# A change to a kernel

A Trainium2 kernel in raw Bass. Each change is traced through the code before it is run; then its result is given, and at the end why.

## The inputs

From the reference program:

~~~python
kernel_name = 'mk_flamingo_gated_d2_seqx_r8_0a5cc0'
~~~

The reference program's inputs, by name, type and shape:

~~~text
x: float32 [16, 64, 512]
ctx_4096: float32 [16, 64, 512]
mask_BxSxS2_ff0: float32 [16, 64, 64]
g_xattn: float32 [2]
g_ffn: float32 [2]
L0_xattn_wq: float32 [512, 4096]
L0_xattn_wk: float32 [512, 1024]
L0_xattn_wv: float32 [512, 1024]
L0_xattn_wo: float32 [4096, 512]
L0_ffn_Wg: float32 [1376, 512]
L0_ffn_Wu: float32 [1376, 512]
L0_ffn_Wd: float32 [512, 1376]
L1_xattn_Wq: float32 [64, 64]
L1_xattn_bq: float32 [64]
L1_xattn_Wk: float32 [64, 64]
L1_xattn_bk: float32 [64]
L1_xattn_Wv: float32 [64, 64]
L1_xattn_bv: float32 [64]
L1_ffn_W_base: float32 [512, 512]
L1_ffn_b_base: float32 [512]
L1_ffn_lora_A: float32 [16, 8, 512]
L1_ffn_lora_B: float32 [16, 512, 8]
L1_ffn_router_W: float32 [16, 512]
L1_ffn_router_b: float32 [16]
L1_ffn_domain_prior: float32 [16]
L1_ffn_active: int32 [4]
~~~

## The kernel

This version passes the check below. Parts that the changes do not touch are left out, as marked.

~~~python
from contextlib import ExitStack
import numpy as np
import concourse.bass as bass
from concourse import mybir
ALU = mybir.AluOpType
ACT = mybir.ActivationFunctionType
F32 = mybir.dt.float32
F32R = mybir.dt.float32r
BF16 = mybir.dt.bfloat16
I32 = mybir.dt.int32
AX_X = mybir.AxisListType.X
P = 128
B, S, D = 16, 64, 512
NT = B * S // P
DC = D // P
HQ, HKV, DH = 32, 8, 128
# ... lines 17 to 21 left out
FT = -(-F // P)
FL = F - (FT - 1) * P
FGROUPS = [(0, 512), (512, 512), (1024, F - 1024)]
NFG = len(FGROUPS)
AREA = 2 * DC * B * S + 6 * DC * DH + 2 * DC * B * S
assert 2 * FT * D <= AREA - 2 * DC * B * S
def f32(ap):
    return ap.bitcast(F32)
# ... lines 30 to 37 left out
class Ctx:
    def __init__(self, nc, stack):
        self.nc, self.stack = nc, stack
    def sb(self, name, shape, dt=F32, stack=None):
        return (stack or self.stack).enter_context(self.nc.sbuf_tensor(name, shape, dt))
    def ps(self, name, shape, dt=F32, stack=None):
        return (stack or self.stack).enter_context(self.nc.psum_tensor(name, shape, dt))
    def sem(self, name):
        return self.stack.enter_context(self.nc.semaphore(name))
# ... lines 47 to 50 left out
def attention_block(cx, K, x_dram, ctx_dram, mask_dram, wq_dram, wk_dram, wv_dram, wo_dram, trig_dram,
                    ffn_dram):
    nc = cx.nc
    with ExitStack() as st:
        def sb(name, shape, dt=F32):
            return cx.sb(name, shape, dt, st)
# ... lines 57 to 91 left out
        sem = cx.sem
# ... lines 93 to 120 left out
        s_av = sem("s_av")
# ... lines 122 to 204 left out
        def _(pe):
# ... lines 206 to 219 left out
            def item(G, pos, part):
# ... lines 221 to 232 left out
                if kind in "kv":
                    hf, w = ITEMS[pos][1], int(kind == "v")
                    wh, wl, ah, al = wkv_hi[w], wkv_lo[w], ctxT_hi, ctxT_lo
                    cols = slice(0, DH)
                else:
# ... lines 238 to 240 left out
                    cols = slice(h * DH, (h + 1) * DH)
# ... lines 242 to 302 left out
            def slot(g, last, jp, u, U, items):
# ... lines 304 to 318 left out
                for tl in range(2):
                    for par in range(2):
                        rows = slice(par * S, (par + 1) * S)
                        mm = pe.matmul(av[par][:, tl * P:(tl + 1) * P], v_nat[rows, 2 * u + tl, :],
                                       probT[rows, tl, :], start=True, stop=True)
                mm.then_inc(s_av, 1)
# ... lines 325 to 333 left out
        def _(act):
            def wq_piece(par, nth, c):
                if c == 0:
                    act.wait_ge(s_wq_in[par], 16 * (nth + 1))
                act.copy(wq_hi[par][:, c, :], wq_raw[:, par, c, :]).then_inc(s_wq_hi, 1)
            def wo_piece(par, nth, c):
                if c == 0:
                    act.wait_ge(s_wo_in[par], 16 * (nth + 1))
                h, cols = c // 2, slice((c % 2) * 256, (c % 2 + 1) * 256)
                act.copy(wo_hi[par][:, h, cols], wo_raw[:, par, h, cols]).then_inc(s_wo_hi, 1)
            def wkv_piece(G, which):
                act.wait_ge(s_wkv_in, 32 * (G + 1))
                act.copy(wkv_hi[which][:, :, :], wkv_raw[which][:, :, :]).then_inc(s_wkv_hi, 1)
# ... lines 347 to 352 left out
            def evacuate(G, pos):
                bankp, stream = proj[pos % 2], NI * G + pos
                if ITEMS[pos][0] == "v":
                    act.wait_ge(s_proj, stream + 1)
                    act.copy(vT[:, :], bankp[:, :]).then_inc(s_proj_read, 1)
                else:
# ... lines 359 to 364 left out
                    act.copy(rope_swap[64:128, rp, :], bankp[0:64, :]).then_inc(s_proj_read, 1)
# ... lines 366 to 399 left out
            def body(g, last):
                for jp, u, U, items in slots(g, last):
# ... lines 402 to 410 left out
                    act.wait_ge(s_av, U + 1)
# ... lines 412 to 429 left out
        def _(dve):
            def lo_tile(n):
# ... lines 432 to 434 left out
                dve.tensor_tensor(out=lo[:, :, t * P:(t + 1) * P],
                                  in0=bank[4 + n % 4][:, :].rearrange("p (c t) -> p c t", c=DC),
                                  in1=f32(hi[:, :, t * P:(t + 1) * P]), op=ALU.subtract).then_inc(s_tr_lo, 1)
# ... lines 438 to 449 left out
            def normalise_tiles(tiles):
                for t in tiles:
                    if t >= 2:
                        dve.wait_ge(s_tr, NT + t - 1)
                    dve.tensor_scalar(xn[t % 2][:, :], K.x[:, t, :], meanvar[:, t, 0:1], rstd[:, t:t + 1],
                                      ALU.subtract, ALU.mult).then_inc(s_xn, 1)
# ... lines 456 to 459 left out
            def times_cos(G, pos):
# ... lines 461 to 464 left out
                dve.tensor_tensor(out=rope_cos[:, rp, :].rearrange("p (b s) -> p b s", s=S),
                                  in0=proj[pos % 2][:, :].rearrange("p (b s) -> p b s", s=S),
                                  in1=cos_b, op=ALU.mult).then_inc(s_cos, 1)
            def soft_first(U, u):
# ... lines 469 to 477 left out
                dve.tensor_tensor(out=pr, in0=pr, in1=row_max[:, u % 2, :].unsqueeze(2).to_broadcast([P, 4, S]),
                                  op=ALU.subtract).then_inc(s_soft, 1)
# ... lines 480 to 485 left out
            def accumulate(T, t, last_pair):
                dve.wait_ge(s_wo, T + 1)
                if last_pair:
                    dve.wait_ge(K.s_res, 2 * t + 2)
                    dve.scalar_tensor_tensor(out=K.x[:, t, :], in0=wo_ps[t % 2][:, :], scalar=K.gate[:, 0:1],
                                             in1=K.x[:, t, :], op0=ALU.mult, op1=ALU.add).then_inc(s_acc, 1)
# ... lines 492 to 507 left out
            dve.sem_inc(s_acc, 2)
# ... lines 509 to 512 left out
            def slot(g, last, jp, u, U, items):
# ... lines 514 to 520 left out
                for par in range(2):
                    dve.tensor_tensor(out=oT_lo[:, :, :, par, :],
                                      in0=av[par][:, 0:2 * P].rearrange("p (t h q) -> p t h q", t=2, h=2),
                                      in1=f32(oT_hi[:, :, :, par, :]), op=ALU.subtract).then_inc(s_oT_lo, 1)
# ... lines 525 to 537 left out
        def _(pool):
            def lo_piece(hi, lo, raw, s_hi, s_lo, value):
                pool.wait_ge(s_hi, value)
                pool.tensor_tensor(out=lo, in0=raw, in1=f32(hi), op=ALU.subtract).then_inc(s_lo, 1)
# ... lines 542 to 544 left out
            def wo_piece(par, j, c):
                h, cols = c // 2, slice((c % 2) * 256, (c % 2 + 1) * 256)
# ... lines 547 to 565 left out
            def rotate(G, pos):
# ... lines 567 to 569 left out
                pool.tensor_tensor(out=sw, in0=sw, in1=sin_b, op=ALU.mult).then_inc(s_rope, 1)
# ... lines 571 to 578 left out
            def add_gated(t):
                pool.wait_ge(s_acc, 2 + 2 * (4 * NPAIR - 2 * UNITS) + t + 1)
                pool.tensor_tensor(out=K.acc[:, t, :], in0=K.acc[:, t, :], in1=K.gate[:, 0:1].to_broadcast([P, D]),
                                   op=ALU.mult).then_inc(K.s_res, 1)
# ... lines 583 to 585 left out
            def normalise(U, u):
                pr = prob[u % 2][:, :, :, :].rearrange("p t b k -> p (t b) k")
                pool.wait_ge(s_soft, 5 * U + 5)
                pool.tensor_tensor(out=pr, in0=pr, in1=row_inv[:, u % 2, :].unsqueeze(2).to_broadcast([P, 4, S]),
                                   op=ALU.mult).then_inc(s_prob, 1)
# ... lines 591 to 622 left out
def ffn_weights(cx, K, W, load_next):
    nc = cx.nc
    with ExitStack() as tmp:
        def sb(name, shape, dt=F32):
            return cx.sb(name, shape, dt, tmp)
# ... lines 628 to 643 left out
        D_PIECES = [(r, lo, n) for r in range(DC) for lo, n in FGROUPS]
        NTILE = 2 * FT
        assert FT // 2 - 1 == DC
        def tiles(eng, step, per_pair=None):
            for w in range(2):
# ... lines 649 to 653 left out
                for r in range(FT - 3, FT):
                    b, rows = (w + r) % 2, P if r < FT - 1 else FL
# ... lines 656 to 659 left out
        with nc.Block() as block:
# ... lines 661 to 679 left out
            def _(dve):
                def scales(w, amax, scale, inv):
                    dve.tensor_scalar(scale, amax, 1.0 / W_QMAX, SCALE_MIN, ALU.mult, ALU.max).then_inc(s_scale, 1)
# ... lines 683 to 689 left out
                for s in (s_quant, s_T_dve):
                    dve.sem_inc(s, 2)
# ... lines 692 to 742 left out
            def _(act):
# ... lines 744 to 750 left out
                def shift_d(m):
                    r, lo, cols = D_PIECES[m]
                    shift(NTILE + m, m % 2, raw_d[:, r, lo:lo + cols], inv_d[:, r:r + 1], P, cols)
                act.sem_inc(s_shift, 2)
                act.sem_inc(s_S_sb, 2)
                act.sem_inc(s_T_act, 2)
                act.wait_ge(s_scale, 2)
                shift_w(0, 0, 0, P)
                def step(w, r, b, rows, nxt):
# ... lines 760 to 766 left out
                    act.copy(W.row[w][:, bass.ds(r * P, rows)], bankS[b][:, 0:rows]).then_inc(s_S_sb, 1)
                    if b == 1:
                        act.copy(W.T[w][:, :, bass.ds(r * P, rows)], bankT[b][:, 0:DC, 0:rows]).then_inc(s_T_act, 2)
                tiles(act, step)
                for m, (r, lo, cols) in enumerate(D_PIECES):
                    if m + 1 < len(D_PIECES):
                        shift_d(m + 1)
                    if m % NFG == 0:
                        act.wait_ge(s_T, NTILE + m + 3)
                        act.copy(W.row_d[:, r * P:(r + 1) * P], bankS[r % 2][:, 0:P]).then_inc(s_S_sb, 1)
            @block.tensor
            def _(pe):
                pe.wait_ge(K.s_ident, 3)
                pe.sem_inc(s_T, 2)
# ... lines 781 to 810 left out
def ffn_block(cx, K, W):
    nc = cx.nc
    with ExitStack() as st:
        def sb(name, shape, dt=F32):
            return cx.sb(name, shape, dt, st)
        def sb2(name, shape, dt=F32):
            return [sb(f"{name}{i}", shape, dt) for i in range(2)]
# ... lines 818 to 836 left out
        sem = cx.sem
# ... lines 838 to 866 left out
        with nc.Block() as block:
            @block.vector
            def _(dve):
                def front_scale(t, i):
                    v = NF * t
                    dve.tensor_scalar(xn[i][:, :], row(K.x, t), meanvar[:, bass.ds(t, 1), 0], rstd[:, bass.ds(t, 1)],
                                      ALU.subtract, ALU.mult).then_inc(s_front, 1)
# ... lines 874 to 890 left out
                def output(t, i):
                    dve.wait_ge(s_down, t + 1)
                    dve.wait_ge(s_add, t + 1)
                    dve.scalar_tensor_tensor(out=y[i][:, :], in0=down_ps[:, :], scalar=h_gate[i][:, :],
                                             in1=W.row_d[:, :], op0=ALU.mult, op1=ALU.mult).then_inc(s_out, 1)
# ... lines 896 to 907 left out
                dve.sem_inc(s_out, 1)
# ... lines 909 to 924 left out
            def _(pool):
                def make_h(t, i, n):
# ... lines 927 to 929 left out
                    pool.tensor_tensor(out=h[i][:, lo:lo + w], in0=gate[b][:, 0:w], in1=up[b][:, 0:w],
                                       op=ALU.mult).then_inc(s_h, 1)
                pool.sem_inc(s_add, 2)
# ... lines 933 to 947 left out
            def _(act):
# ... lines 949 to 952 left out
                def xT_copy(t, i):
                    act.wait_ge(s_xT, t + 1)
                    act.copy(xqT[i][:, :, :], xT_ps[:, 0:DC, :]).then_inc(s_xT_sb, 1)
# ... lines 956 to 959 left out
                def hT_copy(t, i):
# ... lines 961 to 963 left out
                    act.copy(hqT[i][0:FL, FT - 1, :], hT_ps[1][0:FL, FT - 9, :]).then_inc(s_hT_sb, 1)
# ... lines 965 to 968 left out
                def h_int(t, i):
                    act.wait_ge(s_h_shift, t + 1)
                    act.activation(hq[i][:, :], h_shift[:, :], ACT.Copy, bias=-MAGIC).then_inc(s_hq, 1)
                def x_int(t, i):
                    act.wait_ge(s_x_shift, t + 1)
                    act.activation(xq[i][:, :], x_shift[i][:, :], ACT.Copy, bias=-MAGIC).then_inc(s_xq, 1)
                act.sem_inc(s_hT_sb, 1)
# ... lines 976 to 1045 left out
                run_tiles(pe, body)
                h_transpose(NT - 1, 1)
                down(NT - 1, 1)
# ... lines 1049 to 1054 stand in the diff
class Raw1:
    pass
def block1_raw(cx, st):
    R = Raw1()
    def sb(name, shape, dt=F32):
        return cx.sb(name, shape, dt, st)
    R.qkv = [sb(f"l1_raw{i}", [S, S]) for i in range(3)]
    R.base = sb("l1_raw_base", [P, DC, D])
    R.a = sb("l1_raw_a", [P, D])
    R.b = sb("l1_raw_b", [P, DC, P])
    R.r = sb("l1_raw_r", [E_ALL, D])
    R.rb, R.prior = sb("l1_raw_rb", [E_ALL, 1]), sb("l1_raw_prior", [E_ALL, 1])
    R.act_i = sb("l1_act_i", [P, E_ACT], I32)
    R.s_in = cx.sem("s_l1_in")
    R.n_loads = 6 + 6 + E_ALL + 3 + 1
    return R
def load_block1(sp, W, R, a):
    def load(dst, src):
        sp.dma_start(dst, src).then_inc(R.s_in, 16)
# ... lines 1074 to 1079 left out
    for h in range(2):
        rows = slice(h * S, (h + 1) * S)
# ... lines 1082 to 1086 left out
    for i, name in enumerate(("L1_xattn_Wq", "L1_xattn_Wk", "L1_xattn_Wv")):
        load(R.qkv[i][:, :], a[name])
    load(R.act_i[:, :], a["L1_ffn_active"].partition_broadcast(P))
def block1_weights(cx, K, W, R, ctx_dram):
    nc = cx.nc
    with ExitStack() as tmp:
        def sb(name, shape, dt=F32):
            return cx.sb(name, shape, dt, tmp)
        spread = [sb(f"l1_spread{i}", [E_ALL, P]) for i in range(2)]
        act_f = sb("l1_act_f", [P, E_ACT])
        act_neg = sb("l1_act_neg", [P, E_ACT])
# ... lines 1098 to 1104 stand in the diff
        stats, var_eps = sb("l1_stats", [P, NT, 6]), sb("l1_var_eps", [P, NT])
        s_stat = cx.sem("s_l1_stat")
        ps = [cx.ps(f"l1w_ps{i}", [P, 512], F32, tmp) for i in range(8)]
        s_zero, s_in, n_loads = cx.sem("s_l1_zero"), R.s_in, R.n_loads
        s_iota, s_sel = cx.sem("s_l1_iota"), cx.sem("s_l1_sel")
        s_mm, s_ev, s_lo, s_ln = cx.sem("s_l1_mm"), cx.sem("s_l1_ev"), cx.sem("s_l1_lo"), cx.sem("s_l1_ln")
        with nc.Block() as block:
            @block.gpsimd
            def _(pool):
                for i in range(3):
                    pool.memset(W.qkv[i][:, :], 0.0).then_inc(s_zero, 1)
                pool.iota(rank_i[:, :], pattern=[[1, RANK]], base=0, channel_multiplier=0).then_inc(s_iota, 1)
# ... lines 1117 to 1125 left out
            def _(dve):
                dve.wait_ge(s_in, 16 * n_loads)
                dve.wait_ge(s_iota, 2)
                dve.tensor_copy(act_f[:, :], R.act_i[:, :]).then_inc(s_sel, 1)
                dve.tensor_copy(rank_f[:, :], rank_i[:, :]).then_inc(s_sel, 1)
                dve.tensor_copy(part_f[:, :], part_i[:, :]).then_inc(s_sel, 1)
                dve.wait_ge(s_sel, 3)
                dve.tensor_scalar(act_neg[:, :], act_f[:, :], 0.0, float(E_ALL), ALU.is_lt, ALU.mult
                                  ).then_inc(s_sel, 1)
                dve.wait_ge(s_sel, 4)
                dve.tensor_tensor(out=act_neg[:, :], in0=act_f[:, :], in1=act_neg[:, :], op=ALU.add
                                  ).then_inc(s_sel, 1)
                dve.wait_ge(s_sel, 5)
                dve.tensor_scalar(act_f[:, :], act_neg[:, :], 0.0, float(E_ALL - 1), ALU.max, ALU.min
                                  ).then_inc(s_sel, 1)
                dve.wait_ge(s_sel, 6)
                dve.tensor_scalar(sel_e[:, :], act_f[0:E_ALL, :], part_f[0:E_ALL, :], None, ALU.is_equal
                                  ).then_inc(s_sel, 1)
                dve.scalar_tensor_tensor(out=want[:, :, :], in0=act_f[:, :].unsqueeze(2).to_broadcast([P, E_ACT, RANK]),
# ... lines 1145 to 1152 stand in the diff
                dve.wait_ge(K.s_gate, 1)
                dve.tensor_scalar(W.base_row[:, :], W.base_row[:, :], K.gate[:, 3:4], None, ALU.mult
                                  ).then_inc(s_sel, 1)
# ... lines 1156 to 1163 left out
                for c in range(DC):
                    dve.wait_ge(s_ev, c + 1)
                    dve.tensor_tensor(out=W.base_lo[:, c, :], in0=ps[c][:, :], in1=f32(W.base_hi[:, c, :]),
                                      op=ALU.subtract).then_inc(s_lo, 1)
                dve.wait_ge(s_ev, DC + 1)
                dve.tensor_tensor(out=W.low_lo[:, :, :], in0=ps[4][:, 0:DC * NLOW].rearrange("p (c n) -> p c n", c=DC),
                                  in1=f32(W.low_hi[:, :, :]), op=ALU.subtract).then_inc(s_lo, 1)
# ... lines 1171 to 1176 stand in the diff
                pe.wait_ge(K.s_ident, 3)
                for c in range(DC):
                    for o in range(DC):
                        mm = pe.transpose(ps[c][:, o * P:(o + 1) * P], R.base[:, o, c * P:(c + 1) * P], K.ident[:, :])
# ... lines 1181 to 1187 stand in the diff
                for i in range(2):
                    mm = pe.matmul(ps[5][:, i * E_ACT:(i + 1) * E_ACT], spread[i][:, :], sel_e[:, :], start=True, stop=True)
                mm.then_inc(s_mm, 1)
                for c in range(DC):
                    mm = pe.transpose(ps[6][:, c * P:(c + 1) * P], R.b[:, c, :], K.ident[:, :])
                mm.then_inc(s_mm, 1)
                for i in range(3):
# ... lines 1195 to 1201 stand in the diff
                    act.wait_ge(s_mm, c + 1)
                    act.copy(W.base_hi[:, c, :], ps[c][:, :]).then_inc(s_ev, 1)
                act.wait_ge(s_mm, DC + 1)
                act.copy(W.low_hi[:, :, :], ps[4][:, 0:DC * NLOW].rearrange("p (c n) -> p c n", c=DC)).then_inc(s_ev, 1)
                act.wait_ge(s_mm, DC + 3)
                act.copy(bT[:, :], ps[6][:, :]).then_inc(s_ev, 1)
                act.wait_ge(s_mm, DC + 4)
                act.wait_ge(s_zero, 3)
                for i in range(3):
                    for h in range(2):
                        rows = slice(h * S, (h + 1) * S)
# ... lines 1213 to 1219 stand in the diff
        def sb(name, shape, dt=F32):
            return cx.sb(name, shape, dt, st)
        def sb2(name, shape, dt=F32):
            return [sb(f"{name}{i}", shape, dt) for i in range(2)]
        stats, meanvar = sb("b_stats", [P, NT, 6]), sb("b_meanvar", [P, NT, 2])
        var_eps, rstd = sb("b_var_eps", [P, NT]), sb("b_rstd", [P, NT])
# ... lines 1226 to 1232 stand in the diff
        e = [area.take(f"b_e{i}", [P, D]) for i in range(4)]
        eT = [area.take(f"b_eT{i}", [P, DC, D]) for i in range(2)]
        x3 = sb2("b_x3", [P, D])
        x3n = sb("b_x3n", [P, D])
        x3T_hi, x3T_lo = sb("b_x3T_hi", [P, DC, P], F32R), sb("b_x3T_lo", [P, DC, P], F32R)
        x3_stats, x3_mv, x3_ve, x3_rstd = sb("b_x3_stats", [P, 6]), sb("b_x3_mv", [P, 2]), sb("b_x3_ve", [P, 1]), sb("b_x3_rstd", [P, 1])
# ... lines 1239 to 1246 stand in the diff
        av_ps = cx.ps("av_ps", [P, D], F32, st)
        qkv_ps = cx.ps("qkv_ps", [P, D], F32, st)
        y_ps = cx.ps("y_ps", [P, D], F32, st)
        misc_ps = cx.ps("misc_ps", [P, D], F32, st)
        sem = cx.sem
        s_stat, s_rstd = sem("s_b_stat"), sem("s_b_rstd")
# ... lines 1253 to 1262 left out
        s_eT_sb = sem("s_b_eT_sb")
        s_av = sem("s_b_av")
        s_x3 = sem("s_b_x3")
        s_x3_rstd = sem("s_b_x3_rstd")
        s_x3T = sem("s_b_x3T")
        s_x3T_hi, s_x3T_lo = sem("s_b_x3T_hi"), sem("s_b_x3T_lo")
# ... lines 1269 to 1275 stand in the diff
        s_store = [sem(f"s_b_store{i}") for i in range(2)]
        def run_tiles(eng, body):
# ... lines 1278 to 1282 left out
        def qk_bank(t, which):
            return y_ps if which == 1 and isinstance(t, int) and t == 0 else qkv_ps
        def row(tensor, t):
            return tensor[:, bass.ds(t, 1), :].rearrange("p a d -> p (a d)")
        with nc.Block() as block:
            @block.tensor
            def _(pe):
                def q_or_k(t, i, which):
                    if which == 0:
                        pe.wait_ge(K.s_ctx_again, 16)
                    if not (isinstance(t, int) and t == 0):
                        pe.wait_ge(s_qkv_sb, 3 * t + which)
                    pe.matmul(qk_bank(t, which)[:, :], W.qkv[which][:, :], row(K.acc, t), start=True, stop=True
                              ).then_inc(s_qkv, 1)
                def v_item(t, i):
                    pe.wait_ge(s_qkv_sb, 3 * t + 2)
                    pe.wait_ge(s_xn, t + 1)
                    for c in range(DC):
                        mm = pe.matmul(qkv_ps[:, c * P:(c + 1) * P], xn[i][:, c * P:(c + 1) * P], W.qkv[2][:, :],
# ... lines 1302 to 1315 stand in the diff
                    pe.wait_ge(s_w, m + 1)
                    if not (isinstance(m, int) and m < 2):
                        pe.wait_ge(s_eT_sb, m - 1)
# ... lines 1319 to 1334 stand in the diff
                    pe.wait_ge(s_zT_sb, t + 1)
                    for c in range(DC):
                        mm = pe.transpose(misc_ps[:, c * P:(c + 1) * P], x3n[:, c * P:(c + 1) * P], K.ident[:, :])
                    mm.then_inc(s_x3T, 1)
                def base(t, i):
                    pe.wait_ge(s_x3T_lo, t + 1)
                    pe.wait_ge(s_res, t + 1)
                    for c in range(DC):
                        mm = mm3(pe, misc_ps[:, 0:NZ + E_ACT], x3T_hi[:, c, :], x3T_lo[:, c, :], W.low_hi[:, c, :],
                                 W.low_lo[:, c, :], c == 0, c == DC - 1)
                    mm.then_inc(s_y, 1)
                def base_part(chunks):
                    for c in chunks:
                        mm3(pe, y_ps[:, :], x3T_hi[:, c, :], x3T_lo[:, c, :], W.base_hi[:, c, :], W.base_lo[:, c, :],
# ... lines 1349 to 1355 stand in the diff
                    pe.matmul(y_ps[:, :], zT[:, :], W.low_b[:, :], start=False, stop=True).then_inc(s_lora, 1)
                def early(t, i):
# ... lines 1358 to 1360 left out
                def body(t, i, first, last):
                    for n in range(NB):
                        logits(t, i, n)
                        if not first and n == 7:
                            z_T(t - 1)
                        if n >= 2:
# ... lines 1367 to 1376 stand in the diff
                            if n == 2:
                                q_or_k(t + 1, 1 - i, 0)
                            if n == 4:
                                q_or_k(t + 1, 1 - i, 1)
                        if not first:
# ... lines 1382 to 1388 left out
                                base_part([2, 3])
                                lora(t - 1)
# ... lines 1391 to 1400 stand in the diff
                z_T(t)
                lora(t)
            @block.vector
            def _(dve):
# ... lines 1405 to 1413 left out
                def normalise(t, i):
                    dve.tensor_scalar(xn[i][:, :], row(K.x, t), meanvar[:, bass.ds(t, 1), 0], rstd[:, bass.ds(t, 1)],
                                      ALU.subtract, ALU.mult).then_inc(s_xn, 1)
                def lo_q(t, i):
                    dve.wait_ge(s_qk_hi, 2 * t + 1)
                    for par in range(2):
                        own, other = slice(par * S, (par + 1) * S), slice((1 - par) * S, (2 - par) * S)
                        op = dve.scalar_tensor_tensor(out=q_stack[i][par][other, :], in0=qkv_ps[own, :],
                                                      scalar=W.bias[own, 0:1], in1=f32(q_stack[i][par][own, :]),
                                                      op0=ALU.add, op1=ALU.subtract)
                    op.then_inc(s_qkv_sb, 1)
                def lo_k(t, i):
# ... lines 1426 to 1432 stand in the diff
                    dve.wait_ge(s_qkv, 3 * t + 3)
                    dve.tensor_tensor(out=v[i][:, :, :], in0=qkv_ps[:, :].rearrange("p (c n) -> p c n", c=DC),
                                      in1=W.bv_row[:, :].unsqueeze(1).to_broadcast([P, DC, P]), op=ALU.add
                                      ).then_inc(s_qkv_sb, 1)
                def row_max(t, n):
                    dve.wait_ge(s_r, NB * t + n + 1)
                    dve.tensor_reduce(out=neg_max[:, n:n + 1], in_=r_ps[n % 2][:, :], op=ALU.max, axis=AX_X, negate=True
                                      ).then_inc(s_max, 1)
                def reciprocal(t, n):
                    dve.wait_ge(s_e, NB * t + n + 1)
# ... lines 1443 to 1449 stand in the diff
                    dve.bn_stats(x3_stats[:, :], x3[i][:, :]).then_inc(s_x3, 1)
                    dve.wait_ge(s_x3, w + 2)
# ... lines 1452 to 1455 left out
                def x3_normalise(t, i):
                    dve.wait_ge(s_x3_rstd, t + 1)
                    dve.tensor_scalar(x3n[:, :], x3[i][:, :], x3_mv[:, 0:1], x3_rstd[:, :], ALU.subtract, ALU.mult
                                      ).then_inc(s_x3, 1)
                def x3_lo(t):
                    dve.wait_ge(s_x3T_hi, t + 1)
                    dve.tensor_tensor(out=x3T_lo[:, :, :], in0=misc_ps[:, :].rearrange("p (c n) -> p c n", c=DC),
                                      in1=f32(x3T_hi[:, :, :]), op=ALU.subtract).then_inc(s_x3T_lo, 1)
                def route(t):
                    w = 5 * t
                    dve.wait_ge(s_y, t + 1)
                    dve.tensor_tensor(out=logit[:, :], in0=misc_ps[:, NZ:NZ + E_ACT], in1=W.logit_row[:, :], op=ALU.add
                                      ).then_inc(s_z, 1)
                    dve.wait_ge(s_z, w + 1)
                    dve.tensor_reduce(out=neg_lmax[:, :], in_=logit[:, :], op=ALU.max, axis=AX_X, negate=True
                                      ).then_inc(s_z, 1)
                def route_end(t):
                    w = 5 * t
                    dve.wait_ge(s_alpha, t + 1)
                    dve.reciprocal(linv[:, :], lsum[:, :]).then_inc(s_z, 1)
# ... lines 1476 to 1484 stand in the diff
                    dve.wait_ge(s_store[i], 8 * t + (8 if i else 16))
# ... lines 1486 to 1491 stand in the diff
                normalise(0, 0)
                lo_k(0, 0)
                def body(t, i, first, last):
                    for n in range(NB):
# ... lines 1496 to 1498 left out
                        if not first:
# ... lines 1500 to 1512 left out
                        if n == 3 and not first:
                            x3_normalise(t - 1, 1 - i)
                        reciprocal(t, n)
                        if not first:
                            if n == 2:
                                residual(t - 1, 1 - i)
                            if n == 4:
                                x3_lo(t - 1)
# ... lines 1521 to 1526 stand in the diff
                residual(t, 1)
                x3_normalise(t, 1)
# ... lines 1529 to 1534 stand in the diff
                def hi_q(t, i):
                    act.wait_ge(s_qkv, 3 * t + 1)
                    for par in range(2):
                        own = slice(par * S, (par + 1) * S)
                        op = act.activation(q_stack[i][par][own, :], qkv_ps[own, :], ACT.Identity, bias=W.bias[own, 0:1])
                    op.then_inc(s_qk_hi, 1)
                def hi_k(t, i, par):
                    k_ps = qk_bank(t, 1)
                    act.wait_ge(s_qkv, 3 * t + 2)
                    own = slice(par * S, (par + 1) * S)
                    for rows in (own, slice((1 - par) * S, (2 - par) * S)):
                        op = act.activation(k_twice[i][par][rows, :], k_ps[own, :], ACT.Identity, bias=W.bias[own, 1:2])
                    if par == 1:
                        op.then_inc(s_qk_hi, 1)
                def exps(t, n):
                    m = NB * t + n
                    act.wait_ge(s_max, m + 1)
                    if not (isinstance(m, int) and m < 4):
                        act.wait_ge(s_eT, m - 3)
                    act.activation(e[n % 4][:, :], r_ps[n % 2][:, :], ACT.Exp, bias=neg_max[:, n:n + 1],
                                   accum_out=total[:, n:n + 1]).then_inc(s_e, 1)
# ... lines 1556 to 1563 stand in the diff
                    act.copy(x3T_hi[:, :, :], misc_ps[:, :].rearrange("p (c n) -> p c n", c=DC)).then_inc(s_x3T_hi, 1)
                def route_exp(t):
                    act.wait_ge(s_z, 5 * t + 2)
                    act.activation(logit[:, :], logit[:, :], ACT.Exp, bias=neg_lmax[:, :], accum_out=lsum[:, :]
# ... lines 1568 to 1575 stand in the diff
                def copy_before(t, n, first):
                    if n >= 2:
                        copy_T(t, n - 2)
                    elif not first:
                        copy_T(t - 1, NB + n - 2)
                def body(t, i, first, last):
                    for n in range(NB):
                        copy_before(t, n, first)
                        exps(t, n)
                        if not first:
# ... lines 1586 to 1598 left out
                copy_T(t, NB - 2)
                copy_T(t, NB - 1)
# ... lines 1601 to 1603 left out
            @block.gpsimd
            def _(pool):
                def std(part, steps):
# ... lines 1607 to 1612 stand in the diff
                    pool.wait_ge(s_inv, m + 1)
                    pool.tensor_tensor(out=e[n % 4][:, :], in0=e[n % 4][:, :],
                                       in1=inv_total[:, n:n + 1].to_broadcast([P, D]), op=ALU.mult).then_inc(s_w, 1)
# ... lines 1616 to 1642 left out
            def _(sp):
# ... lines 1644 to 1648 left out
                for i in range(2):
                    sp.sem_inc(s_store[i], 16)
# ... lines 1651 to 1657 left out
def setup_block(cx, K, gx_dram, gf_dram):
    nc = cx.nc
    K.x = cx.sb("x_res", [P, NT, D])
    K.acc = cx.sb("acc", [P, NT, D])
    K.area_base = nc.sbuf_base
    cx.sb("area", [P, AREA])
    first = Area(nc, K.area_base, 4 * AREA)
    K.raw = [first.take(f"w_raw{i}", [P, FT, D]) for i in range(2)]
    first.used = 4 * (AREA - 2 * DC * B * S)
    K.raw_d = first.take("w_raw_d", [P, DC, F])
    K.s_w_in = [cx.sem(f"s_w_in{i}") for i in range(3)]
    K.w_amax = cx.sb("w_amax", [P, 2, FT])
    K.s_w_amax = cx.sem("s_w_amax_g")
    K.meanvar, K.rstd = cx.sb("meanvar_ffn", [P, NT, 2]), cx.sb("f_rstd", [P, NT])
    K.s_res = cx.sem("s_res")
    K.ident = cx.sb("ident", [P, P])
    K.ident_b = cx.sb("ident_b", [P, P], BF16)
    K.minus_half = cx.sb("minus_half", [P, NT])
    K.log_eps = cx.sb("log_eps", [P, 1])
    K.s_ctx_again = cx.sem("s_ctx_again")
    K.gate = cx.sb("gate", [P, 4])
    K.s_ident = cx.sem("s_ident")
    K.s_gate_in = cx.sem("s_gate_in")
    K.s_gate = cx.sem("s_gate")
    with nc.Block() as block:
        @block.gpsimd
        def _(pool):
            pool.memset(K.ident[:, :], 0.0).then_inc(K.s_ident, 1)
# ... lines 1686 to 1691 left out
            pool.tensor_copy(K.ident_b[:, :], K.ident[:, :]).then_inc(K.s_ident, 1)
# ... lines 1693 to 1698 left out
def build(nc, a):
    with ExitStack() as stack:
        cx, K = Ctx(nc, stack), Keep()
# ... lines 1702 to 1705 left out
        with ExitStack() as st1:
            W1 = Keep()
            W1.qkv = [cx.sb(f"l1_qkv{i}", [P, P], F32, st1) for i in range(3)]
            W1.base_hi = cx.sb("l1_base_hi", [P, DC, D], F32R, st1)
# ... lines 1710 to 1716 stand in the diff
            W1.bv_row = cx.sb("l1_bv_row", [P, P], F32, st1)
            with ExitStack() as st:
                W = Keep()
# ... lines 1720 to 1723 left out
                with ExitStack() as raw:
                    raw1 = block1_raw(cx, raw)
                    ffn_weights(cx, K, W, lambda sp: load_block1(sp, W1, raw1, a))
# ... lines 1727 to 1748 left out
~~~

## The check

Each version is built for the chip and then run in the instruction-level simulator with its race detector on. The run must end, and the outputs must be finite and agree with the reference within bounds. A version can fail by a data race, a semaphore race, a deadlock, NaN or inf, wrong values, a read of memory that it has not written, or a refusal by the build. The simulator fills memory that was never written with NaN and refuses most reads of bytes that still belong to an earlier tile.

## Change 1, to the kernel above

~~~diff
--- before.py
+++ after.py
@@ -1049,6 +1049,7 @@
 E_ALL, E_ACT, RANK = 16, 4, 8
 NZ = E_ACT * RANK
 NLOW = NZ + E_ACT
+ZREP = P // NZ
 LORA_SCALING = 2.0
 LOG_EPS = 1e-12
 NB = 8
@@ -1098,7 +1099,7 @@
         rank_i, rank_f = sb("l1_rank_i", [P, RANK], I32), sb("l1_rank_f", [P, RANK])
         part_i, part_f = sb("l1_part_i", [P, 1], I32), sb("l1_part_f", [P, 1])
         want = sb("l1_want", [P, E_ACT, RANK])
-        sel = sb("l1_sel", [P, NZ])
+        sel = sb("l1_sel", [P, ZREP, NZ])
         sel_e = sb("l1_sel_e", [E_ALL, E_ACT])
         bT = sb("l1_bT", [P, D])
         log_prior = sb("l1_log_prior", [P, E_ACT])
@@ -1145,8 +1146,9 @@
                                          scalar=float(RANK), in1=rank_f[:, :].unsqueeze(1).to_broadcast([P, E_ACT, RANK]),
                                          op0=ALU.mult, op1=ALU.add).then_inc(s_sel, 1)
                 dve.wait_ge(s_sel, 8)
-                dve.tensor_scalar(sel[:, :], want[:, :, :].rearrange("p j r -> p (j r)"), part_f[:, :], None,
-                                  ALU.is_equal).then_inc(s_sel, 1)
+                dve.tensor_scalar(sel[:, :, :],
+                                  want[:, :, :].rearrange("p j r -> p (j r)").unsqueeze(1).to_broadcast([P, ZREP, NZ]),
+                                  part_f[:, :], None, ALU.is_equal).then_inc(s_sel, 1)
                 dve.wait_ge(s_in, 16 * n_loads)
                 dve.tensor_copy(spread[0][:, :], R.rb[:, :].to_broadcast([E_ALL, P])).then_inc(s_sel, 1)
                 dve.tensor_copy(spread[1][:, :], R.prior[:, :].to_broadcast([E_ALL, P])).then_inc(s_sel, 1)
@@ -1171,6 +1173,10 @@
                 dve.wait_ge(s_ln, 1)
                 dve.tensor_tensor(out=W.logit_row[:, :], in0=ps[5][:, 0:E_ACT], in1=log_prior[:, :], op=ALU.add
                                   ).then_inc(s_lo, 1)
+                dve.wait_ge(s_ev, DC + 3)
+                low = slice(P // 2, P)
+                dve.scalar_tensor_tensor(out=W.low_b[low, :], in0=ps[6][low, :], scalar=LORA_SCALING,
+                                         in1=f32(W.low_b[low, :]), op0=ALU.mult, op1=ALU.subtract).then_inc(s_lo, 1)
             @block.tensor
             def _(pe):
                 pe.wait_ge(s_in, 16 * n_loads)
@@ -1181,7 +1187,7 @@
                     mm.then_inc(s_mm, 1)
                 pe.wait_ge(s_sel, 11)
                 for c in range(DC):
-                    pe.matmul(ps[4][:, c * NLOW:c * NLOW + NZ], R.a[:, c * P:(c + 1) * P], sel[:, :], start=True, stop=True)
+                    pe.matmul(ps[4][:, c * NLOW:c * NLOW + NZ], R.a[:, c * P:(c + 1) * P], sel[:, 0, :], start=True, stop=True)
                     mm = pe.matmul(ps[4][:, c * NLOW + NZ:(c + 1) * NLOW], R.r[:, c * P:(c + 1) * P], sel_e[:, :],
                                    start=True, stop=True)
                 mm.then_inc(s_mm, 1)
@@ -1195,7 +1201,8 @@
                     mm = pe.transpose(ps[7][0:S, i * S:(i + 1) * S], R.qkv[i][:, :], K.ident[0:S, 0:S])
                 mm.then_inc(s_mm, 1)
                 pe.wait_ge(s_ev, DC + 2)
-                pe.matmul(ps[6][0:NZ, :], sel[:, :], bT[:, :], start=True, stop=True).then_inc(s_mm, 1)
+                pe.matmul(ps[6][:, :], sel[:, :, :].rearrange("p a n -> p (a n)"), bT[:, :], start=True, stop=True
+                          ).then_inc(s_mm, 1)
             @block.scalar
             def _(act):
                 for c in range(DC):
@@ -1213,7 +1220,7 @@
                         act.copy(W.qkv[i][rows, rows], ps[7][0:S, i * S:(i + 1) * S])
                 act.activation(log_prior[:, :], ps[5][:, E_ACT:2 * E_ACT], ACT.Ln, bias=K.log_eps[:, :]).then_inc(s_ln, 1)
                 act.wait_ge(s_mm, DC + 5)
-                act.mul(W.low_b[:, :], ps[6][0:NZ, :], LORA_SCALING).then_inc(s_ev, 1)
+                act.mul(W.low_b[:, :], ps[6][:, :], LORA_SCALING).then_inc(s_ev, 1)
 def block1(cx, K, W, out_dram):
     nc = cx.nc
     with ExitStack() as st:
@@ -1226,7 +1233,7 @@
         xn = sb2("b_xn", [P, D])
         q_stack = [sb2(f"b_q_stack{i}", [P, D], F32R) for i in range(2)]
         k_twice = [sb2(f"b_k_twice{i}", [P, D], F32R) for i in range(2)]
-        k_lo = sb2("b_k_lo", [P, D], F32R)
+        k_lo = [sb2(f"b_k_lo{i}", [P, D], F32R) for i in range(2)]
         v = sb2("b_v", [P, DC, P])
         neg_max, total, inv_total = sb("b_neg_max", [P, NB]), sb("b_total", [P, NB]), sb("b_inv", [P, NB])
         area = Area(nc, K.area_base, 4 * AREA)
@@ -1239,8 +1246,8 @@
         pad = sb("b_pad", [P, 1])
         logit, neg_lmax, lsum, linv = sb("b_logit", [P, E_ACT]), sb("b_neg_lmax", [P, 1]), sb("b_lsum", [P, 1]), sb("b_linv", [P, 1])
         alpha = sb("b_alpha", [P, E_ACT])
-        z = sb("b_z", [P, E_ACT, RANK])
-        zT = sb("b_zT", [NZ, P])
+        z = sb("b_z", [P, ZREP, E_ACT, RANK])
+        zT = sb("b_zT", [P, P], F32R)
         result = sb2("b_result", [P, D])
         r_ps = [cx.ps(f"r_ps{i}", [P, D], F32, st) for i in range(2)]
         eT_ps = [cx.ps(f"eT_ps{i}", [P, D], F32, st) for i in range(2)]
@@ -1269,7 +1276,8 @@
         s_y = sem("s_b_y")
         s_z = sem("s_b_z")
         s_alpha = sem("s_b_alpha")
-        s_zT, s_zT_sb = sem("s_b_zT"), sem("s_b_zT_sb")
+        s_zT, s_zT_hi, s_zT_sb = sem("s_b_zT"), sem("s_b_zT_hi"), sem("s_b_zT_sb")
+        s_klo_zero = sem("s_b_klo_zero")
         s_lora = sem("s_b_lora")
         s_x3b = sem("s_b_x3b")
         s_res = sem("s_b_res")
@@ -1302,14 +1310,16 @@
                                        start=True, stop=True)
                     mm.then_inc(s_qkv, 1)
                 def logits(t, i, n):
-                    m, par, tb = NB * t + n, n // 4, n % 4
+                    m, par, tb = NB * t + n, n % 2, n // 2
                     if n == 0:
                         pe.wait_ge(s_qkv_sb, 3 * t + 2)
+                        if isinstance(t, int) and t == 0:
+                            pe.wait_ge(s_klo_zero, 4)
                     if not (isinstance(m, int) and m < 2):
                         pe.wait_ge(s_e, m - 1)
-                    own, cols = slice(par * S, (par + 1) * S), slice(tb * P, (tb + 1) * P)
+                    cols = slice(tb * P, (tb + 1) * P)
                     pe.matmul(r_ps[n % 2][:, :], q_stack[i][par][:, cols], k_twice[i][par][:, :], start=True, stop=False)
-                    pe.matmul(r_ps[n % 2][:, :], q_stack[i][par][own, cols], k_lo[i][own, :], start=False, stop=True
+                    pe.matmul(r_ps[n % 2][:, :], q_stack[i][par][:, cols], k_lo[i][par][:, :], start=False, stop=True
                               ).then_inc(s_r, 1)
                 def weights_T(t, n):
                     m = NB * t + n
@@ -1319,16 +1329,18 @@
                     for c in range(DC):
                         mm = pe.transpose(eT_ps[n % 2][:, c * P:(c + 1) * P], e[n % 4][:, c * P:(c + 1) * P], K.ident[:, :])
                     mm.then_inc(s_eT, 1)
-                def attend(t, i, n):
-                    par, tb = n // 4, n % 4
-                    pe.wait_ge(s_eT_sb, NB * t + n + 1)
-                    if n == 0:
+                def attend(t, i, tb):
+                    pe.wait_ge(s_eT_sb, NB * t + 2 * tb + 2)
+                    if tb == 0:
                         pe.wait_ge(s_qkv_sb, 3 * t + 3)
                         if not (isinstance(t, int) and t == 0):
                             pe.wait_ge(s_x3, 5 * t - 4)
-                    ch, cols = slice(par * S, (par + 1) * S), slice(tb * P, (tb + 1) * P)
+                    cols = slice(tb * P, (tb + 1) * P)
                     for c in range(DC):
-                        mm = pe.matmul(av_ps[ch, cols], v[i][:, c, ch], eT[par][:, c, cols], start=(c == 0), stop=(c == DC - 1))
+                        for par in range(2):
+                            ch = slice(par * S, (par + 1) * S)
+                            mm = pe.matmul(av_ps[ch, cols], v[i][:, c, ch], eT[par][:, c, cols],
+                                           start=(c == 0), stop=(c == DC - 1))
                     mm.then_inc(s_av, 1)
                 def x3_T(t, i):
                     pe.wait_ge(s_x3, 5 * t + 5)
@@ -1349,7 +1361,7 @@
                             c == 0, False)
                 def z_T(t):
                     pe.wait_ge(s_z, 5 * t + 5)
-                    pe.transpose(misc_ps[0:NZ, 0:P], z[:, :, :].rearrange("p j r -> p (j r)"), K.ident[:, :]
+                    pe.transpose(misc_ps[:, 0:P], z[:, :, :, :].rearrange("p a j r -> p (a j r)"), K.ident[:, :]
                                  ).then_inc(s_zT, 1)
                 def lora(t):
                     pe.wait_ge(s_zT_sb, t + 2)
@@ -1367,10 +1379,10 @@
                             weights_T(t, n - 2)
                         elif not first:
                             weights_T(t - 1, NB + n - 2)
-                        if n >= 3:
-                            attend(t, i, n - 3)
-                        elif not first:
-                            attend(t - 1, 1 - i, NB + n - 3)
+                        if n in (4, 6):
+                            attend(t, i, n // 2 - 2)
+                        elif n in (0, 2) and not first:
+                            attend(t - 1, 1 - i, n // 2 + 2)
                         if n == 0:
                             v_item(t, i)
                         if not last:
@@ -1391,10 +1403,9 @@
                 run_tiles(pe, body)
                 t = NT - 1
                 weights_T(t, NB - 2)
-                attend(t, 1, NB - 3)
+                attend(t, 1, 2)
                 weights_T(t, NB - 1)
-                attend(t, 1, NB - 2)
-                attend(t, 1, NB - 1)
+                attend(t, 1, 3)
                 x3_T(t, 1)
                 base(t, 1)
                 base_part(range(DC))
@@ -1426,7 +1437,7 @@
                     dve.wait_ge(s_qk_hi, 2 * t + 2)
                     for par in range(2):
                         own = slice(par * S, (par + 1) * S)
-                        op = dve.scalar_tensor_tensor(out=k_lo[i][own, :], in0=qk_bank(t, 1)[own, :], scalar=W.bias[own, 1:2],
+                        op = dve.scalar_tensor_tensor(out=k_lo[i][par][own, :], in0=qk_bank(t, 1)[own, :], scalar=W.bias[own, 1:2],
                                                       in1=f32(k_twice[i][par][own, :]), op0=ALU.add, op1=ALU.subtract)
                     op.then_inc(s_qkv_sb, 1)
                 def add_v(t, i):
@@ -1443,7 +1454,7 @@
                     dve.reciprocal(inv_total[:, n:n + 1], total[:, n:n + 1]).then_inc(s_inv, 1)
                 def residual(t, i):
                     w = 5 * t
-                    dve.wait_ge(s_av, NB * (t + 1))
+                    dve.wait_ge(s_av, NB // 2 * (t + 1))
                     dve.scalar_tensor_tensor(out=x3[i][:, :], in0=av_ps[:, :], scalar=K.gate[:, 1:2], in1=row(K.x, t),
                                              op0=ALU.mult, op1=ALU.add).then_inc(s_x3, 1)
                     dve.wait_ge(s_x3, w + 1)
@@ -1476,9 +1487,18 @@
                     dve.wait_ge(s_z, w + 3)
                     dve.tensor_scalar(alpha[:, :], logit[:, :], linv[:, :], None, ALU.mult).then_inc(s_z, 1)
                     dve.wait_ge(s_z, w + 4)
-                    dve.tensor_tensor(out=z[:, :, :], in0=misc_ps[:, 0:NZ].rearrange("p (j r) -> p j r", j=E_ACT),
-                                      in1=alpha[:, :].unsqueeze(2).to_broadcast([P, E_ACT, RANK]), op=ALU.mult
-                                      ).then_inc(s_z, 1)
+                    dve.tensor_tensor(out=z[:, :, :, :],
+                                      in0=misc_ps[:, 0:NZ].rearrange("p (j r) -> p j r", j=E_ACT).unsqueeze(1)
+                                      .to_broadcast([P, ZREP, E_ACT, RANK]),
+                                      in1=alpha[:, :].unsqueeze(1).unsqueeze(3).to_broadcast([P, ZREP, E_ACT, RANK]),
+                                      op=ALU.mult).then_inc(s_z, 1)
+                def zT_lo(t):
+                    dve.wait_ge(s_zT_hi, t + 1)
+                    for a in (1, 3):
+                        rows = slice(a * NZ, (a + 1) * NZ)
+                        op = dve.tensor_tensor(out=zT[rows, :], in0=misc_ps[rows, 0:P], in1=f32(zT[rows, :]),
+                                               op=ALU.subtract)
+                    op.then_inc(s_zT_sb, 1)
                 def finish(t, i):
                     dve.wait_ge(s_lora, t + 1)
                     dve.wait_ge(s_x3b, t + 1)
@@ -1486,6 +1506,7 @@
                     dve.scalar_tensor_tensor(out=result[i][:, :], in0=y_ps[:, :], scalar=K.gate[:, 3:4], in1=x3[i][:, :],
                                              op0=ALU.mult, op1=ALU.add).then_inc(s_res, 1)
                 dve.sem_inc(s_res, 1)
+                dve.sem_inc(s_zT_sb, 1)
                 statistics([0], 0)
                 lo_q(0, 0)
                 dve.wait_ge(s_rstd, 1)
@@ -1521,6 +1542,7 @@
                             if n == 5:
                                 route(t - 1)
                             if n == 7:
+                                zT_lo(t - 1)
                                 finish(t - 1, 1 - i)
                 run_tiles(dve, body)
                 t = NT - 1
@@ -1529,6 +1551,7 @@
                 x3_lo(t)
                 route(t)
                 route_end(t)
+                zT_lo(t)
                 finish(t, 1)
             @block.scalar
             def _(act):
@@ -1556,8 +1579,8 @@
                 def copy_T(t, n):
                     m = NB * t + n
                     act.wait_ge(s_eT, m + 1)
-                    cols = slice((n % 4) * P, (n % 4 + 1) * P)
-                    act.copy(eT[n // 4][:, :, cols], eT_ps[n % 2][:, :].rearrange("p (c n) -> p c n", c=DC)
+                    cols = slice((n // 2) * P, (n // 2 + 1) * P)
+                    act.copy(eT[n % 2][:, :, cols], eT_ps[n % 2][:, :].rearrange("p (c n) -> p c n", c=DC)
                              ).then_inc(s_eT_sb, 1)
                 def x3_hi(t):
                     act.wait_ge(s_x3T, t + 1)
@@ -1568,8 +1591,7 @@
                                    ).then_inc(s_alpha, 1)
                 def zT_copy(t):
                     act.wait_ge(s_zT, t + 1)
-                    act.copy(zT[:, :], misc_ps[0:NZ, 0:P]).then_inc(s_zT_sb, 1)
-                act.sem_inc(s_zT_sb, 1)
+                    act.copy(zT[:, :], misc_ps[:, 0:P]).then_inc(s_zT_hi, 1)
                 hi_q(0, 0)
                 hi_k(0, 0, 0)
                 hi_k(0, 0, 1)
@@ -1607,6 +1629,10 @@
                     pool.wait_ge(s_stat, steps)
                     pool.tensor_tensor(out=rstd[:, part], in0=var_eps[:, part], in1=K.minus_half[:, part], op=ALU.pow
                                        ).then_inc(s_rstd, 1)
+                for i in range(2):
+                    for par in range(2):
+                        pool.memset(f32(k_lo[i][par][(1 - par) * S:(2 - par) * S, :]), 0.0).then_inc(s_klo_zero, 1)
+                pool.wait_ge(s_klo_zero, 4)
                 std(slice(0, 1), 3)
                 def weigh(t, n):
                     m = NB * t + n
@@ -1710,7 +1736,7 @@
             W1.base_lo = cx.sb("l1_base_lo", [P, DC, D], F32R, st1)
             W1.low_hi = cx.sb("l1_low_hi", [P, DC, NLOW], F32R, st1)
             W1.low_lo = cx.sb("l1_low_lo", [P, DC, NLOW], F32R, st1)
-            W1.low_b = cx.sb("l1_low_b", [NZ, D], F32, st1)
+            W1.low_b = cx.sb("l1_low_b", [P, D], F32R, st1)
             W1.logit_row = cx.sb("l1_logit_row", [P, E_ACT], F32, st1)
             W1.base_row = cx.sb("l1_base_row", [P, D], F32, st1)
             W1.bias = cx.sb("l1_bias", [P, 2], F32, st1)
~~~

### Trace

1. Hunks in order.
- `ZREP = P // NZ` = 128/32 = 4.
- `sel` becomes [P,4,32], written by a broadcast `tensor_scalar`.
- New DVE op on `W.low_b[64:128]` from `ps[6]`, after `s_ev >= DC+3`.
- The `ps[4]` matmul uses `sel[:, 0, :]`; the `ps[6]` matmul and `act.mul` cover 128 rows.
- `k_lo` becomes [i][par]; `z` [P,4,4,8]; `zT` [P,P] F32R; new `s_zT_hi`, `s_klo_zero`.
- `logits`: par = n%2, tb = n//2, full-height second matmul.
- `attend` is per tb with both parities; new call sites and tail.
- `z_T` writes `misc_ps[:, 0:P]`.
- `lo_k` writes `k_lo[i][par][own]`; `residual` waits 4(t+1).
- Broadcast `z`; new `zT_lo`; the preload of `s_zT_sb` moves to DVE.
- `copy_T` index swap; `zT_copy` increments `s_zT_hi`.
- Pool memsets on `k_lo`; `low_b` becomes [P,D] F32R.

2. `low_b` ordering. `s_ev`: four `base_hi` copies (4), `low_hi` (5), `bT` (6), `act.mul` (7 = DC+3). Only ACT increments it, and the Trainium skill, "PSUM — Partial Sum Buffer", gives ScalarE a strict FIFO queue. The DVE wait is met by the `act.mul` alone, so its read of `ps[6]` and its overwrite of `low_b` follow the ACT access. PE overwrites `ps[6]` only after `pe.wait_ge(s_ev, DC + 2)`, the `bT` copy. Both DVE inputs start at partition 64.

3. LoRA values. Rows of `ps[6]`: four copies of B. `low_b` = [Bhi, Bhi, Blo, Blo]. `zT_copy` writes zhi on all four 32-row blocks; `zT_lo` replaces blocks 1 and 3 with psum − zhi. `zT` = [zhi, zlo, zhi, zlo]. The contraction gives zhi·Bhi + zlo·Bhi + zhi·Blo + zlo·Blo, the full product. The scale 2.0 is applied in both the hi and lo terms. Both matmul operands are F32R.

4. `s_zT_sb`. Preload 1, `zT_lo(t)` brings it to t+2; `lora(t)` waits t+2. `x3_T(t)` waits t+1, i.e. `zT_lo(t-1)`, which itself waits `s_zT_hi >= t`, so both readers of `misc_ps` finish before PE rewrites it. `zT_copy(t)` overwrites `zT` after `z_T(t)`, which PE issues after `lora(t-1)`; matmuls complete in program order. The increment sits on the last of two DVE ops with disjoint rows. Does the loop block? In DVE body t, n=7: `zT_lo(t-1)` needs ACT `zT_copy(t-1)`, which needs PE `z_T(t-1)` at n=7, waiting `s_z >= 5t` from `route_end`. `finish(t-1)` already needed that chain through `lora`. The placement of `route_end` and `zT_copy` in the bodies is left out. `zT_lo` adds only a DVE step immediately before `finish`, so no new cycle appears.

5. `k_lo` zeros. Pool writes rows `(1-par)*S:(2-par)*S`, `lo_k` writes `own`: disjoint. PE waits `s_klo_zero >= 4` at t=0, n=0, covering all four tiles, including i=1; the `isinstance(t, int) and t == 0` form is also what selects `qk_bank`. The `q_stack` other rows hold q_lo, times zero gives zero, so the sum equals the old half-height product. The memset writes an F32 view of an F32R tile with value 0; the Trainium skill does not say whether the build restricts that.

6. Early reads in `logits`. n=1 now reads par 1. `s_qkv_sb >= 3t+2` at n=0 is `lo_k`'s increment, which follows `s_qk_hi >= 2t+2`, the last `hi_k` op for par 1, and `lo_q`. Both parities are ready. The `k_lo[i]` rewrite for t+2 follows `q_or_k(t+2)` on PE, issued after all `logits(t)`.

7. `eT` mapping. `copy_T(t,n)` writes `eT[n%2]` columns n//2; `attend(tb)` reads both parities at columns tb and waits m+1 = 8t+2tb+2, the copy n = 2tb+1. t=0, tb=0: wait 2, called at n=4; `weights_T(0,1)` was issued at n=3. tb=1 at n=6 waits 4, `weights_T(3)` at n=5. tb=2 at next n=0 waits 8t+6, `weights_T(5)` at n=7. tb=3 at next n=2 waits 8t+8, `weights_T(7)` at next n=1. Tail, t=7: `attend(t,1,2)` waits 62, `attend(t,1,3)` waits 64 after `weights_T(t,7)`. Each producer precedes the wait.

8. Overwrite of `eT`. `copy_T(t+1,n)` waits `s_eT` from `weights_T(t+1,n)`, issued at body t+1 step n+2. Columns 0 were read at body t n=4; columns 1 at t n=6; columns 2 at t+1 n=0, rewritten from step 6; columns 3 at t+1 n=2, rewritten from step 8. All readers come earlier on PE. `v[i]`: read last at body t+1 n=2, rewritten for t+2 after `v_item(t+2)`.

9. `s_av` and deadlock. Four increments per tile: `residual(t-1)` waits 4t, reached by `attend(t-1,3)` at PE body t n=2, the same position as the old last attend. DVE calls it at n=2 after `reciprocal(t,2)`. `attend(t,0)` at n=4 waits `s_x3 >= 5t-4`, residual's first op for t-1; previously at n=3. It needs `exps(t,2)`, needing `logits(t,2)`, issued before. `x3_T`'s placement is left out. `av_ps` is read by DVE only between `attend(t-1,3)` and `attend(t,0)`: no bank conflict.

10. Interleaved groups in `av_ps`. Does par 1's start clear par 0's bits? The order is c0/par0 start, c0/par1 start, then accumulates. The Trainium skill, "PSUM — Partial Sum Buffer", says a first matmul clears bits over the bank only on the quadrants it writes, and groups in different quadrants are independent. par 0 writes partitions 0–63, par 1 writes 64–127, M=64 each, so par 0's bits survive. The page warns about different row tiles sharing a bank; both use all 128 rows and differ in column tile. A later tb start clears bits of finished columns but not data.

11. Legality. `z` op: in0 PSUM dims [4 (step 0), 4, 8], in1 [4, 4, 8] with zero steps: three free dims, one PSUM input. `zT_lo` ranges 32–63 and 96–127 start on quadrant boundaries, one SBUF input. The transpose of [128,128] F32 fits `misc_ps[:, 0:P]`; `z_T` waits `s_z >= 5t+5`, after `route` and the `z` op have read `misc_ps`.

12. Space. `k_lo` adds 2 × 2048 B; `z` adds 384 B; `sel` 384 B; `zT` and `low_b` keep their bytes per partition. About 4.5 KiB in block1; the full total cannot be formed from the printed allocations.

13. No fault certain on the printed lines. Residual risks: build refusal on SBUF space or the F32-view memset of an F32R tile, and a simulator rule on interleaved accumulation groups. The riskiest new access is the interleaved `av_ps` accumulation, closed by `ch = slice(par * S, (par + 1) * S)` placing groups in separate quadrants; next is the `k_lo` read, closed by `pe.wait_ge(s_klo_zero, 4)`. The forecast is a pass.

Verdict before the run: it passes the check (chance of passing: 66 in 100).

### Result

The version passed the check. It also gave the right result on a Trainium2 chip.

## Why change 1 passed

A near version failed with a data race:

~~~text
RaceCondition: Serialization hazard (Pool instruction with Q7 core 0 writing SBUF partitions 64-79 then Pool instruction with Q7 core 4 writing SBUF partitions 64-79): the earlier instruction is Pool instruction #471 and engine Pool is only synchronized with Pool instructions through #468 when the current instruction issues; two Q7 cores both reading, or both writing, the same 16 SBUF partitions at the same time can corrupt data and hang the Pool engine (seen on trn2 hardware). Make the Pool engine wait for the earlier instruction's completion before it issues the current one.
Earlier instruction:
[cut]
~~~

From that version to this one:

~~~diff
--- before.py
+++ after.py
@@ -1633,4 +1633,5 @@
                     for par in range(2):
                         pool.memset(f32(k_lo[i][par][(1 - par) * S:(2 - par) * S, :]), 0.0).then_inc(s_klo_zero, 1)
+                pool.wait_ge(s_klo_zero, 4)
                 std(slice(0, 1), 3)
                 def weigh(t, n):
~~~

The weakest place was on the Pool queue, between the new `k_lo` memsets and the op after them. For par = 0 the memset covers `(1 - par) * S:(2 - par) * S`, partitions 64–127. The message shows core 0 writing 64–79 in #471, likely the second par = 0 memset. It then shows core 4 writing 64–79, likely in `std(slice(0, 1), 3)`, whose `tensor_tensor` writes `rstd` on all 128 partitions. The message does not name either op.

The deciding rule comes from the message: two Q7 cores must not both write, or both read, the same 16 partitions at once. The rule is about partitions, and these two ops write different tensors. `std` waits only on `s_stat`, which left Pool synchronized only through #468. `pool.wait_ge(s_klo_zero, 4)` holds Pool until all four memsets complete, and it is the only line that differs. `pe.wait_ge(s_klo_zero, 4)` orders PE alone.

The Trainium skill, "GPSIMD Engine Reference", agrees that consecutive Pool instructions are no barrier between cores. The near version on a chip: not run.

The trace in hindsight. The trace missed the line that the near version shows to be needed. Step 5 checked the memsets against PE and `lo_k`. It never checked their Pool neighbour `std` or `pool.wait_ge(s_klo_zero, 4)`, and step 13 ranked `av_ps` riskiest. Steps 7 to 10 carried the forecast, and their counts hold. Steps 2, 4, 6, 9 and 12 rested partly on left-out lines. Step 5 left the F32-view memset open. The pass settles SBUF space, that memset and the interleaved `av_ps` groups, and the chip run gave the right result.

To carry over. When a change adds Pool instructions on a partition range that starts at 64, check the next Pool instruction that writes those partitions, even in another tensor. If different Q7 cores would write the same 16 partitions in the two, Pool itself must wait for the earlier instructions' completion, by a semaphore wait or an explicit drain, since another engine's wait alone does not order the Q7 cores.
